# Decoder layer with self-attention, cross-attention and a quantised gated feed-forward network

A Trainium2 kernel in raw Bass, and a series of changes to it. Each change is traced through the code, then its result is given.

The kernel runs one decoder layer over B batches of 128 tokens, as a software pipeline whose attention slots work on up to five consecutive batches and whose feed-forward slots work on up to six. Each engine has its own program: `sp` issues the loads and stores, PE does the matmuls and transposes into PSUM, ACT does exponentials, SiLU and evacuations, and the vector engine and Pool do reductions, scaling and elementwise work. The first and last slots are written out with a subset of stages, and `Fori` loops cover the full slots between them, but for `ffn_slot(2, 1)`, which is written out; `at(half, u, back)` turns a slot into a batch index and a buffer parity. Order between instructions comes from counting semaphores: `done` waits until a producer has finished batch j, and `free` waits until an earlier batch has released a buffer. The stores wait on `y_out_ready`, which Pool raises once per batch in `add_residual`.

## The inputs

The reference program's inputs, by name, type and shape:

~~~text
x: float32 [8, 128, 256]
ctx_2048: float32 [8, 128, 256]
mask_BxS2_bk0: bool [8, 128]
L0_attn_Wq: float32 [256, 256]
L0_attn_bq: float32 [256]
L0_attn_Wk: float32 [256, 64]
L0_attn_bk: float32 [64]
L0_attn_Wv: float32 [256, 64]
L0_attn_bv: float32 [64]
L0_attn_Wo: float32 [64, 256]
L0_attn_bo: float32 [256]
L0_ffn_w_gate_up: float32 [1408, 256]
L0_ffn_w_down: float32 [256, 704]
~~~

## The kernel

This version passes the check below. Parts that the changes do not touch are left out, as marked.

~~~python
from contextlib import ExitStack
import numpy as np
import concourse.bass as bass
from concourse import mybir
F32 = mybir.dt.float32
F32R = mybir.dt.float32r
BF16 = mybir.dt.bfloat16
I16 = mybir.dt.int16
U8 = mybir.dt.uint8
ALU = mybir.AluOpType
ACT = mybir.ActivationFunctionType
AX = mybir.AxisListType
N_Q, N_KV = 16, 4
LN_EPS = 1e-5
QMAX = 127.0
Q_EPS = 1e-8
MASKED = -1e30
ATTENTION = (0, 1, 2, 3, 4)
FFN = (0, 1, 2, 3, 4, 5)
def rope_table(tokens, d):
    inv_freq = (1.0 / np.float32(10000.0) ** (np.arange(d // 2, dtype=np.float32) * np.float32(2.0) / np.float32(d)))
    emb = np.arange(tokens, dtype=np.float32)[:, None] * inv_freq.astype(np.float32)[None, :]
    cos, sin = np.cos(emb), np.sin(emb)
    return np.concatenate([cos, cos, -sin, sin], axis=1).astype(np.float32)
def decoder_layer(nc, x, ctx_in, mask, Wq, bq, Wk, bk, Wv, bv, Wo, bo, w_gu, w_down, rope, out):
    B, T, D = x.shape
    P = 128
    G = N_Q // N_KV
    H = N_KV
    DH = D // N_Q
    CKV = H * DH
    DC = D // P
    FF = w_down.shape[1]
    WT = 2 * FF // P
    FH = FF // 2
    FC = -(-FF // P)
    FL = FF - (FC - 1) * P
    QKV = 3 * CKV
    W1_FIRST = 4
    SELF_SCALE = 1.0 / float(np.sqrt(np.float32(DH)))
    CROSS_SCALE = 1.0 / float(np.sqrt(np.float32(D)))
    assert T == P and B % 2 == 0 and 2 * FF % P == 0 and FH <= 512 and WT == B + 3
    with ExitStack() as stack:
        def sb(name, shape, dt=F32):
            return stack.enter_context(nc.sbuf_tensor(name, shape, dt))
# ... lines 46 to 148 left out
        bank = [stack.enter_context(nc.psum_tensor(f"bank{i}", [P, 512], F32)) for i in range(8)]
# ... lines 150 to 164 left out
        ps_d = bank[2]
        names = """waits_passed ident_zero ident_ready ident_b_ready causal_zero causal_ready const_ready pow_exp_ready
            wqkv_q wqkv_ready bias_q b_parts_ready excluded_ready any_valid_ready valid_psum valid_ready
            ln1_stats_done ln1_mv_done ln1_var_ready ln1_rstd_done ln1_ready exp_loaded b_step ln1_now_ready zeros_ready
# ... lines 169 to 183 left out
        s = {n: stack.enter_context(nc.semaphore(n)) for n in names}
        x_in_loaded = [stack.enter_context(nc.semaphore(f"x_in_loaded{i}")) for i in range(2)]
        ctx_loaded = [stack.enter_context(nc.semaphore(f"ctx_loaded{i}")) for i in range(2)]
        out_stored = [stack.enter_context(nc.semaphore(f"out_stored{i}")) for i in range(2)]
        def done(eng, name, j):
            eng.wait_ge(s[name], j + 1)
        def free(eng, name, j, back=1):
            if type(j) is int and j < back:
                return
            eng.wait_ge(s[name], j + 1 - back)
        def passed(eng):
            eng.sem_inc(s["waits_passed"], 1)
        def at(half, u, back):
            q = (u - back) // 2
            return 2 * half + (u - back), (u - back) % 2, half + q
        block = stack.enter_context(nc.Block())
        @block.sync
        def _(sp):
            def load_x(j, par):
                sp.dma_start(x_in[par][:, :], x[j]).then_inc(x_in_loaded[par], 16)
            def load_ctx(j, par):
                sp.dma_start(ctx_sb[par][:, :], ctx_in[j]).then_inc(ctx_loaded[par], 16)
            load_x(0, 0)
            sp.dma_start(wq_raw[:, :, :], Wq.rearrange("(c p) n -> p c n", p=P)).then_inc(s["wqkv_loaded"], 16)
            sp.dma_start(wk_raw[:, :, :], Wk.rearrange("(c p) n -> p c n", p=P)).then_inc(s["wqkv_loaded"], 16)
            sp.dma_start(wqkv[:, :, 2 * CKV:QKV], Wv.rearrange("(c p) n -> p c n", p=P)).then_inc(s["wqkv_loaded"], 16)
            sp.dma_start(b_raw[:, 0:D], bq.unsqueeze(0).to_broadcast([3, D])).then_inc(s["bias_loaded"], 16)
            sp.dma_start(b_raw[:, D:D + CKV], bk.unsqueeze(0).to_broadcast([3, CKV])).then_inc(s["bias_loaded"], 16)
            sp.dma_start(b_raw[:, D + CKV:D + 2 * CKV], bv.unsqueeze(0).to_broadcast([3, CKV])).then_inc(s["bias_loaded"], 16)
            load_x(1, 1)
            w1_tiles = w_gu.rearrange("(o p) n -> p o n", p=P)
            sp.dma_start(w1_raw[:, 0:W1_FIRST, :], w1_tiles[:, 0:W1_FIRST, :]).then_inc(s["w1_first_loaded"], 16)
            sp.dma_start(rope_sb[:, :], rope).then_inc(s["rope_loaded"], 16)
            sp.dma_start(resid[:, :, :], x.rearrange("b t d -> t b d")).then_inc(s["resid_loaded"], 16)
            sp.dma_start(mask_row[:, :], mask.rearrange("b t -> (b t)").unsqueeze(0)).then_inc(s["mask_loaded"], 16)
            sp.dma_start(wo_aug[0:CKV, :], Wo).then_inc(s["wo_loaded"], 16)
            sp.dma_start(wo_aug[CKV:CKV + 1, :], bo.unsqueeze(0)).then_inc(s["wo_loaded"], 16)
            sp.dma_start(w1_raw[:, W1_FIRST:WT, :], w1_tiles[:, W1_FIRST:WT, :]).then_inc(s["w1_loaded"], 16)
            load_ctx(0, 0)
            load_ctx(1, 1)
            sp.dma_start(w2_raw[:, :, :], w_down.rearrange("(c p) n -> p c n", p=P)).then_inc(s["w2_loaded"], 16)
            for j in (2, 3):
                free(sp, "xn1_ready", j, 2)
                load_x(j, j % 2)
            with sp.Fori(0, (B - 4) // 2) as half:
                for u in (0, 1):
                    j = 2 * half + u
                    sp.wait_ge(s["xn1_ready"], j + 3)
                    load_x(j + 4, u)
                    sp.wait_ge(s["readout_done"], j + 1)
                    load_ctx(j + 2, u)
            for j in (B - 2, B - 1):
                free(sp, "readout_done", j, 2)
                load_ctx(j, j % 2)
            with sp.Fori(0, B // 2) as half:
                for u in (0, 1):
                    j = 2 * half + u
                    done(sp, "y_out_ready", j)
                    sp.dma_start(out[j], resid[:, j, :]).then_inc(out_stored[u], 16)
            for u in (0, 1):
                sp.wait_ge(out_stored[u], 16 * (B // 2))
        @block.tensor
        def _(pe):
            def transpose_xn1(half, u):
                k, par, n = at(half, u, 0)
                o = 2 * k if type(k) is int and k < 3 else k + 3
                free(pe, "w1_lo_ready", o)
                done(pe, "xn1_ready", k)
                for c in range(DC):
                    last = nc.tensor.transpose(ps_lnw[:, c * T:(c + 1) * T], xn1[par][:, c * P:(c + 1) * P], ident[:, :])
                last.then_inc(s["xn1_transposed"], 1)
            def transpose_w1(o, par, k):
                free(pe, "w1_lo_ready", o)
                done(pe, "w1_q_ready", o)
                for c in range(DC):
                    last = nc.tensor.transpose(ps_lnw[:, D + c * P:D + (c + 1) * P],
                                               w1_q[par][:, c * P:(c + 1) * P], ident[:, :])
                last.then_inc(s["w1_transposed"], 1)
            def project(half, u):
                k, _, _ = at(half, u, 0)
                done(pe, "xn1_T_ready", k)
                nc.tensor.matmul(ps_qkv[:, 0:QKV], ones_b[:, :], b_parts[:, :], start=True, stop=False)
                for c in range(DC):
                    last = nc.tensor.matmul(ps_qkv[:, 0:QKV], xn1_T[:, c, :], wqkv[:, c, :],
                                            start=False, stop=c == DC - 1)
                last.then_inc(s["qkv_done"], 1)
            def transpose_qk(half, u):
                k, _, _ = at(half, u, 0)
                done(pe, "qk_ready", k)
                passed(pe)
                for i in range(2):
                    last = nc.tensor.transpose(ps_qkv[0:CKV, D + i * T:D + (i + 1) * T],
                                               qk_rot[:, i * CKV:(i + 1) * CKV], ident[:, :])
                last.then_inc(s["qk_transposed"], 1)
            def self_scores(half, u):
                j, par, _ = at(half, u, 0)
                nc.tensor.matmul(ps_s[:, :], ident_b[:, :], causal[:, :, :], start=True, stop=False)
                done(pe, "k_block_ready", j)
                nc.tensor.matmul(ps_s[:, :], qk_T[par][:, 0, :], k_block[par][:, :, :],
                                 start=False, stop=True).then_inc(s["scores_done"], 1)
            def transpose_p(half, u):
                j, par, _ = at(half, u, 1)
                done(pe, "p_ready", j)
                for h in range(H):
                    last = nc.tensor.transpose(ps_p[:, h * T:(h + 1) * T], p_self[par][:, h, :], ident[:, :])
                last.then_inc(s["p_transposed"], 1)
            def weigh_values(half, u):
                j, par, _ = at(half, u, 1)
                done(pe, "p_T_ready", j)
                free(pe, "x1_ready", j)
                for h in range(H):
                    last = nc.tensor.matmul(ps_y[:, h * (DH + 1):(h + 1) * (DH + 1)], p_self_T[:, h, :],
                                            v_ones[par][:, h, :], start=True, stop=True)
                last.then_inc(s["y_done"], 1)
            def transpose_y(half, u):
                j, _, _ = at(half, u, 2)
                done(pe, "y_ready", j)
                nc.tensor.transpose(ps_y[0:CKV + 1, YT0:YT0 + T], y_aug[:, :], ident[:, :]).then_inc(s["y_transposed"], 1)
            def project_out(half, u):
                j, _, _ = at(half, u, 2)
                done(pe, "y_T_ready", j)
                nc.tensor.matmul(ps_y[:, YO0:YO0 + D], y_T[:, :], wo_aug[:, :],
                                 start=True, stop=True).then_inc(s["attn_done"], 1)
            def transpose_xc(half, u):
                j, par, n = at(half, u, 3)
                done(pe, "xc_ready", j)
                pe.wait_ge(ctx_loaded[par], 16 * (n + 1))
                for c in range(DC):
                    nc.tensor.transpose(ps_xc[:, c * T:(c + 1) * T], xc[par][:, c * P:(c + 1) * P], ident[:, :])
                for c in range(DC):
                    last = nc.tensor.transpose(ps_xc[:, D + c * T:D + (c + 1) * T],
                                               ctx_sb[par][:, c * P:(c + 1) * P], ident[:, :])
                last.then_inc(s["xc_transposed"], 1)
            def cross_scores(half, u):
                j, _, _ = at(half, u, 3)
                done(pe, "xc_T_ready", j)
                nc.tensor.matmul(ps_c[:, 0:T], big_row[0:1, :], excluded[0:1, bass.ds(j * T, T)], start=True, stop=False)
                for c in range(DC):
                    last = nc.tensor.matmul(ps_c[:, 0:T], xc_T[:, c, :], xc_T[:, DC + c, :],
                                            start=False, stop=c == DC - 1)
                last.then_inc(s["cross_scores_done"], 1)
            def transpose_cross_p(half, u):
                j, par, _ = at(half, u, 4)
                done(pe, "cross_p_ready", j)
                nc.tensor.transpose(ps_r[:, 0:T], p_cross[par][:, :], ident[:, :]).then_inc(s["cross_p_transposed"], 1)
            def readout(half, u):
                j, par, _ = at(half, u, 4)
                done(pe, "cross_p_T_ready", j)
                nc.tensor.matmul(ps_r[:, D:2 * D], p_cross_T[:, :], ctx_sb[par][:, :],
                                 start=True, stop=True).then_inc(s["readout_done"], 1)
            def attention_slot(half, u, stages=ATTENTION, tiles=()):
                if 2 in stages:
                    transpose_y(half, u)
                if 4 in stages:
                    transpose_cross_p(half, u)
                if 0 in stages:
                    transpose_xn1(half, u)
                if 2 in stages:
                    project_out(half, u)
                if 0 in stages:
                    project(half, u)
                if 3 in stages:
                    transpose_xc(half, u)
                if 1 in stages:
                    transpose_p(half, u)
                for o, par in tiles:
                    transpose_w1(o, par, half)
                if 0 in stages:
                    transpose_qk(half, u)
                if 4 in stages:
                    readout(half, u)
                if 3 in stages:
                    cross_scores(half, u)
                if 1 in stages:
                    weigh_values(half, u)
                if 0 in stages:
                    self_scores(half, u)
            def ps16(ps):
                return ps[:, :].bitcast(BF16)
            pe.wait_ge(s["ident_ready"], 1)
            pe.wait_ge(s["wqkv_ready"], 1)
            pe.wait_ge(s["wqkv_loaded"], 48)
            pe.wait_ge(s["const_ready"], 3)
            pe.wait_ge(s["b_parts_ready"], 1)
            pe.wait_ge(s["ident_b_ready"], 1)
            pe.wait_ge(s["causal_ready"], 1)
            attention_slot(0, 0, (0,), [(0, 0), (1, 1)])
            attention_slot(0, 1, (0, 1), [(2, 0), (3, 1)])
            pe.wait_ge(s["excluded_ready"], 1)
            nc.tensor.matmul(ps_r[:, 0:B], ones[0:1, :], any_valid[0:1, :], start=True, stop=True).then_inc(s["valid_psum"], 1)
            pe.wait_ge(s["wo_loaded"], 32)
            attention_slot(1, 0, (0, 1, 2), [(4, 0), (5, 1)])
            attention_slot(1, 1, (0, 1, 2, 3), [(6, 0)])
            pe.wait_ge(s["valid_ready"], 1)
            with pe.Fori(2, B // 2) as half:
                for u in (0, 1):
                    attention_slot(half, u, tiles=[(2 * half + u + 3, 1 - u)])
            attention_slot(B // 2, 0, (1, 2, 3, 4))
            attention_slot(B // 2, 1, (2, 3, 4))
            pe.wait_ge(s["w2_int_ready"], DC)
            for c in range(DC):
                for f in range(FC):
                    n = P if f < FC - 1 else FL
                    last = nc.tensor.transpose(ps16(ps_w2[c])[0:n, f * P:(f + 1) * P],
                                               w2_int[:, c, f * P:f * P + n].bitcast(BF16), ident_b[:, :])
            last.then_inc(s["w2_transposed"], 1)
            pe.wait_ge(s["w2_diag_ready"], 1)
            nc.tensor.matmul(ps_w2_row[:, 0:D], ones[:, :], w2_diag[:, :, :],
                             start=True, stop=True).then_inc(s["w2_row_done"], 1)
            def transpose_x(half, u):
                k, par, _ = at(half, u, 0)
                done(pe, "x_int_ready", k)
                for c in range(DC):
                    last = nc.tensor.transpose(ps16(ps_x)[:, c * T:(c + 1) * T],
                                               x_int[par][:, c * P:(c + 1) * P].bitcast(BF16), ident_b[:, :])
                last.then_inc(s["x_transposed"], 1)
            def gate_up(half, u):
                j, _, _ = at(half, u, 1)
                done(pe, "x_T_ready", j)
                for banks, side, emptied, signal in ((ps_gate, 0, "gate_ready", "gate_done"),
                                                     (ps_up, FF, "up_ready", "up_done")):
                    free(pe, emptied, j)
                    for c in range(DC):
                        for w in (w1_hi, w1_lo):
# ... lines 408 to 413 left out
            def transpose_h(half, u):
# ... lines 415 to 417 left out
                for f in range(FC):
                    n = P if f < FC - 1 else FL
                    last = nc.tensor.transpose(ps16(ps_h)[0:n, f * T:(f + 1) * T],
                                               h_int[:, f * P:f * P + n].bitcast(BF16), ident_b[:, :])
                last.then_inc(s["h_transposed"], 1)
            def down(half, u):
                j, _, _ = at(half, u, 4)
                free(pe, "ffn_ready", j)
                done(pe, "h_T_ready", j)
                for f in range(FC):
                    n = P if f < FC - 1 else FL
                    last = nc.tensor.matmul(ps_d[:, 0:D], h_T[0:n, f, :], w2_T[0:n, f, :],
                                            start=f == 0, stop=f == FC - 1)
                last.then_inc(s["down_done"], 1)
            def ffn_slot(half, u, stages=FFN):
                if 1 in stages:
                    gate_up(half, u)
                if 3 in stages:
                    transpose_h(half, u)
                if 0 in stages:
                    transpose_x(half, u)
                if 4 in stages:
                    down(half, u)
# ... lines 441 to 446 left out
            attention_slot(B // 2 + 1, 1, (4,))
            ffn_slot(1, 0, (0, 1, 2))
            ffn_slot(1, 1, (0, 1, 2, 3))
            ffn_slot(2, 0, (0, 1, 2, 3, 4))
            ffn_slot(2, 1)
            with pe.Fori(3, B // 2) as half:
                for u in (0, 1):
                    ffn_slot(half, u)
            ffn_slot(B // 2, 0, (1, 2, 3, 4, 5))
            ffn_slot(B // 2, 1, (2, 3, 4, 5))
            ffn_slot(B // 2 + 1, 0, (3, 4, 5))
            ffn_slot(B // 2 + 1, 1, (4, 5))
            ffn_slot(B // 2 + 2, 0, (5,))
        @block.scalar
        def _(act):
            def evacuate_xn1(half, u):
                k, _, _ = at(half, u, 0)
                done(act, "xn1_transposed", k)
                nc.scalar.copy(xn1_T[:, :, :], ps_lnw[:, 0:D].rearrange("p (c t) -> p c t", c=DC)).then_inc(s["xn1_T_ready"], 1)
            def upper_w1(o):
                done(act, "w1_transposed", o)
                nc.scalar.copy(w1_hi[:, :, bass.ds(o * P, P)],
                               ps_lnw[:, D:2 * D].rearrange("p (c t) -> p c t", c=DC)).then_inc(s["w1_hi_ready"], 1)
            def evacuate_qk(half, u):
                k, par, _ = at(half, u, 0)
                done(act, "qk_transposed", k)
                nc.scalar.copy(qk_T[par][:, :, :], ps_qkv[0:CKV, D:2 * D].rearrange("p (i t) -> p i t", i=2)).then_inc(s["qk_T_ready"], 1)
            def exp_self(half, u):
                j, par, _ = at(half, u, 1)
                done(act, "shifted_ready", j)
                nc.scalar.activation(p_self[par][:, :, :], s_shifted[:, :, :], ACT.Exp, scale=SELF_SCALE).then_inc(s["p_ready"], 1)
            def evacuate_p(half, u):
                j, _, _ = at(half, u, 1)
                done(act, "p_transposed", j)
                nc.scalar.copy(p_self_T[:, :, :], ps_p[:, :].rearrange("p (h t) -> p h t", h=H)).then_inc(s["p_T_ready"], 1)
            def evacuate_y(half, u):
                j, _, _ = at(half, u, 2)
                done(act, "y_transposed", j)
                nc.scalar.copy(y_T[:, :], ps_y[0:CKV + 1, YT0:YT0 + T]).then_inc(s["y_T_ready"], 1)
# ... lines 486 to 491 left out
            def evacuate_xc(half, u):
                j, _, _ = at(half, u, 3)
                done(act, "xc_transposed", j)
                nc.scalar.copy(xc_T[:, :, :], ps_xc[:, :].rearrange("p (c t) -> p c t", c=2 * DC)).then_inc(s["xc_T_ready"], 1)
# ... lines 496 to 500 left out
            def evacuate_cross_p(half, u):
                j, _, _ = at(half, u, 4)
                done(act, "cross_p_transposed", j)
                nc.scalar.copy(p_cross_T[:, :], ps_r[:, 0:T]).then_inc(s["cross_p_T_ready"], 1)
            def quantise_w1(o, par):
                done(act, "w1_inv_ready", o)
                free(act, "w1_q_ready", o, 2)
                nc.scalar.mul(w1_int[par][:, :], w1_raw[:, o, :], w1_inv[par][:, 0:1]).then_inc(s["w1_int_ready"], 1)
            def attention_slot(half, u, stages=ATTENTION, tiles=()):
                if 2 in stages:
                    evacuate_y(half, u)
                if 4 in stages:
                    evacuate_cross_p(half, u)
                if 0 in stages:
                    evacuate_xn1(half, u)
                for o, par in tiles:
                    quantise_w1(o, par)
                if 1 in stages:
                    exp_self(half, u)
                if 3 in stages:
                    evacuate_xc(half, u)
                for o, par in tiles:
                    upper_w1(o)
                if 0 in stages:
                    evacuate_qk(half, u)
                if 1 in stages:
                    evacuate_p(half, u)
                if 2 in stages:
                    centre(half, u)
                if 3 in stages:
                    exp_cross(half, u)
# ... lines 532 to 555 left out
            def silu_gate(half, u):
                j, par, _ = at(half, u, 1)
                done(act, "gate_done", j)
                for i in range(2):
                    last = nc.scalar.activation(gate[par][:, i, :], ps_gate[i][:, 0:FH], ACT.Silu, scale=x_scale[par][:, 0:1])
                last.then_inc(s["gate_ready"], 1)
            def evacuate_up(half, u):
                j, par, _ = at(half, u, 1)
# ... lines 564 to 567 left out
            def quantise_x(half, u):
                j, par, _ = at(half, u, 0)
                done(act, "x_inv_ready", j)
                nc.scalar.mul(x_int[par][:, :], xn3[par][:, :], x_inv[par][:, 0:1]).then_inc(s["x_int_ready"], 1)
            def ffn_slot(half, u, stages=FFN):
                if 1 in stages:
                    evacuate_x(half, u)
                if 3 in stages:
                    quantise_h(half, u)
                if 1 in stages:
                    silu_gate(half, u)
                if 0 in stages:
                    quantise_x(half, u)
                if 1 in stages:
                    evacuate_up(half, u)
# ... lines 583 to 585 left out
            attention_slot(B // 2 + 1, 1, (4,))
            ffn_slot(1, 0, (0, 1, 2))
            ffn_slot(1, 1, (0, 1, 2, 3))
            ffn_slot(2, 0, (0, 1, 2, 3, 4))
            ffn_slot(2, 1)
            with act.Fori(3, B // 2) as half:
                for u in (0, 1):
                    ffn_slot(half, u)
            ffn_slot(B // 2, 0, (1, 2, 3, 4, 5))
            ffn_slot(B // 2, 1, (2, 3, 4, 5))
            ffn_slot(B // 2 + 1, 0, (3, 4, 5))
            ffn_slot(B // 2 + 1, 1, (4, 5))
            ffn_slot(B // 2 + 2, 0, (5,))
        @block.vector
        def _(dve):
            def broadcast(ap, n):
                return ap.unsqueeze(2).to_broadcast([ap.shape[0], ap.shape[1], n])
            nc.vector.memset(ones[:, :], 1.0).then_inc(s["const_ready"], 1)
            nc.vector.memset(ones_b[:, :], 1.0).then_inc(s["const_ready"], 1)
            nc.vector.memset(big_row[:, :], -MASKED).then_inc(s["const_ready"], 1)
            nc.vector.memset(pow_exp[:, :], -0.5).then_inc(s["pow_exp_ready"], 1)
            nc.vector.memset(y_aug[:, :], 1.0)
            for i in range(2):
                last = nc.vector.memset(v_ones[i][:, :, :], 1.0)
            last.then_inc(s["zeros_ready"], 1)
            def stats_1(first, n):
                dve.wait_ge(s["ln1_stats_done"], n)
                for j in range(first, n):
                    last = nc.vector.bn_aggr(ln1_mv[:, j, :], ln1_stats[:, j, :])
                last.then_inc(s["ln1_mv_done"], 1)
                dve.wait_ge(s["ln1_mv_done"], 1 if first == 0 else 2)
                nc.vector.tensor_scalar(ln1_negmean[:, first:n], ln1_mv[:, first:n, 0], -1.0, None, ALU.mult)
                nc.vector.tensor_scalar(ln1_var[:, first:n], ln1_mv[:, first:n, 1], LN_EPS, None, ALU.add).then_inc(s["ln1_var_ready"], 1)
            for j in range(2):
                dve.wait_ge(x_in_loaded[j], 16)
                nc.vector.bn_stats(ln1_stats[:, j, :], x_in[j][:, :]).then_inc(s["ln1_stats_done"], 1)
            stats_1(0, 2)
            dve.wait_ge(s["wqkv_loaded"], 48)
            for c in range(DC):
                for h in range(H):
                    last = nc.vector.tensor_reduce(
                        wqkv[:, c, h * DH:(h + 1) * DH].rearrange("p (t f) -> p f t", t=2),
                        wq_raw[:, c, h * G * DH:(h + 1) * G * DH].rearrange("p (g f t) -> p f t g", g=G, t=2),
                        AX.X, ALU.add)
                last = nc.vector.tensor_copy(wqkv[:, c, CKV:2 * CKV].rearrange("p (h t f) -> p h t f", h=H, t=2),
                                             wk_raw[:, c, :].rearrange("p (h f t) -> p h t f", h=H, t=2))
# ... lines 632 to 642 left out
            for i in range(2):
                dve.wait_ge(s["b_step"], 2 * i + 1)
                nc.vector.tensor_copy(b_upper[:, :], rests[i][:, :]).then_inc(s["b_step"], 1)
                dve.wait_ge(s["b_step"], 2 * i + 2)
                nc.vector.tensor_tensor(rests[i + 1][:, :], rests[i][:, :], b_upper[:, :], ALU.subtract).then_inc(s["b_step"], 1)
            dve.wait_ge(s["ident_ready"], 1)
            nc.vector.tensor_scalar(b_sum[:, :], b_qkv[:, :], ident[0:3, 0:1], None, ALU.mult).then_inc(s["b_step"], 1)
            dve.wait_ge(s["b_step"], 6)
            nc.vector.scalar_tensor_tensor(b_sum[:, :], b_rest[0][:, :], ident[0:3, 1:2], b_sum[:, :], ALU.mult, ALU.add).then_inc(s["b_step"], 1)
            dve.wait_ge(s["b_step"], 7)
            nc.vector.scalar_tensor_tensor(b_parts[:, :], b_rest[1][:, :], ident[0:3, 2:3], b_sum[:, :],
                                           ALU.mult, ALU.add).then_inc(s["b_parts_ready"], 1)
            nc.vector.tensor_copy(ident_b[:, :], ident[:, :]).then_inc(s["ident_b_ready"], 1)
            cos_hf = rope_sb[:, 0:DH].unsqueeze(1).to_broadcast([P, 2 * H, DH])
            sin_thf = rope_sb[:, DH:2 * DH].rearrange("p (t f) -> p t f", t=2)
            heads = ps_qkv[:, 0:2 * CKV].rearrange("p (h d) -> p h d", d=DH)
            swapped = ps_qkv[:, 0:2 * CKV].rearrange("p (h t f) -> p t h f", t=2, f=DH // 2)
            rs = rot_sin[:, :].rearrange("p (h t f) -> p t h f", t=2, f=DH // 2)
            def rotate(half, u):
                k, par, _ = at(half, u, 0)
                done(dve, "qkv_done", k)
                nc.vector.tensor_tensor(rot_cos[:, :].rearrange("p (h d) -> p h d", d=DH), heads, cos_hf,
                                        ALU.mult).then_inc(s["rot_cos_done"], 1)
                for t in range(2):
                    last = nc.vector.tensor_tensor(rs[:, t], swapped[:, 1 - t],
# ... lines 668 to 674 left out
            def shift_scores(half, u):
                j, _, _ = at(half, u, 1)
                done(dve, "scores_done", j)
                nc.vector.tensor_reduce(s_negmax[:, :], scores, AX.X, ALU.max, negate=True).then_inc(s["negmax_done"], 1)
                done(dve, "negmax_done", j)
                free(dve, "p_ready", j)
                nc.vector.tensor_tensor(s_shifted[:, :, :], scores, broadcast(s_negmax[:, :], T), ALU.add).then_inc(s["shifted_ready"], 1)
            def normalise_y(half, u):
# ... lines 683 to 696 left out
            def cross_max(half, u):
# ... lines 698 to 700 left out
                done(dve, "cross_scores_done", j)
                nc.vector.tensor_reduce(c_negmax[:, :], ps_c[:, 0:T], AX.X, ALU.max, negate=True).then_inc(s["cross_negmax_done"], 1)
                done(dve, "cross_negmax_done", j)
                nc.vector.tensor_scalar(c_bias[:, :], c_negmax[:, :], c_scale[par][:, 0:1], None, ALU.mult).then_inc(s["cross_bias_ready"], 1)
# ... lines 705 to 714 left out
            def scale_w1(o, par):
                nc.vector.tensor_reduce(w1_amax[:, :], w1_raw[:, o, :], AX.X, ALU.max,
                                        apply_absolute_value=True).then_inc(s["w1_amax_done"], 1)
                done(dve, "w1_amax_done", o)
                free(dve, "w1_q_ready", o, 2)
# ... lines 720 to 726 left out
            def attention_slot(half, u, stages=ATTENTION, tiles=()):
                for o, par in tiles:
                    scale_w1(o, par)
                if 1 in stages:
                    shift_scores(half, u)
                if 0 in stages:
                    rotate(half, u)
                if 2 in stages:
                    residual_1(half, u)
                for o, par in tiles:
                    lower_w1(o)
                if 4 in stages:
                    residual_2(half, u)
                if 3 in stages:
                    cross_max(half, u)
                if 1 in stages:
                    normalise_y(half, u)
# ... lines 744 to 766 left out
            dve.wait_ge(s["w2_loaded"], 16)
            nc.vector.tensor_reduce(w2_amax[:, :], w2_raw[:, :, :], AX.X, ALU.max, apply_absolute_value=True).then_inc(s["w2_amax_done"], 1)
            dve.wait_ge(s["w2_amax_done"], 1)
            nc.vector.tensor_scalar(w2_scale[:, :], w2_amax[:, :], 1.0 / QMAX, Q_EPS, ALU.mult, ALU.max).then_inc(s["w2_scale_done"], 1)
            dve.wait_ge(s["w2_scale_done"], 1)
            nc.vector.reciprocal(w2_inv[:, :], w2_scale[:, :]).then_inc(s["w2_inv_ready"], 1)
            for c in range(DC):
                last = nc.vector.tensor_scalar(w2_diag[:, c, :], ident[:, :], w2_scale[:, c:c + 1], None, ALU.mult)
            last.then_inc(s["w2_diag_ready"], 1)
            attention_slot(B // 2, 0, (1, 2, 3, 4))
# ... lines 777 to 785 left out
            def stats_3(half, u):
                k, _, _ = at(half, u, 0)
                nc.vector.bn_stats(ln3_stats[:, :], resid[:, k, :]).then_inc(s["ln3_stats_done"], 1)
# ... lines 789 to 797 left out
            def normalise_3(half, u):
                k, par, _ = at(half, u, 0)
                done(dve, "ln3_rstd_ready", k)
                nc.vector.tensor_scalar(xn3[par][:, :], resid[:, k, :], ln3_mv[:, 0:1], ln3_rstd[par][:, 0:1],
                                        ALU.subtract, ALU.mult).then_inc(s["xn3_ready"], 1)
                done(dve, "xn3_ready", k)
                nc.vector.tensor_reduce(x_amax[:, :], xn3[par][:, :], AX.X, ALU.max, apply_absolute_value=True).then_inc(s["x_amax_done"], 1)
            def keep_x_scale(half, u):
                j, par, _ = at(half, u, 2)
                done(dve, "x_scale_done", j)
                nc.vector.tensor_copy(x_scale_h[par][:, :], x_scale[par][:, :]).then_inc(s["x_scale_h_ready"], 1)
            def scale_x(half, u):
                k, par, _ = at(half, u, 0)
                done(dve, "x_amax_done", k)
                free(dve, "gate_ready", k, 2)
                nc.vector.tensor_scalar(x_scale[par][:, :], x_amax[:, :], 1.0 / QMAX, Q_EPS, ALU.mult, ALU.max).then_inc(s["x_scale_done"], 1)
            def invert_x_scale(half, u):
                k, par, _ = at(half, u, 0)
                done(dve, "x_scale_done", k)
                nc.vector.reciprocal(x_inv[par][:, :], x_scale[par][:, :]).then_inc(s["x_inv_ready"], 1)
            def scale_h(half, u):
                j, par, _ = at(half, u, 2)
                done(dve, "hid_ready", j)
                nc.vector.tensor_reduce(h_amax[:, :], hid[par][:, :], AX.X, ALU.max, apply_absolute_value=True).then_inc(s["h_amax_done"], 1)
                done(dve, "x_scale_h_ready", j)
                done(dve, "h_amax_done", j)
                nc.vector.tensor_scalar(h_max_scaled[:, :], h_amax[:, :], x_scale_h[par][:, 0:1], None, ALU.mult).then_inc(s["h_max_done"], 1)
                done(dve, "h_max_done", j)
                nc.vector.tensor_scalar(h_scale[par][:, :], h_max_scaled[:, :], 1.0 / QMAX, Q_EPS, ALU.mult, ALU.max).then_inc(s["h_scale_done"], 1)
            def invert_h_scale(half, u):
                j, par, _ = at(half, u, 3)
                done(dve, "h_scale_done", j)
                nc.vector.reciprocal(h_inv[:, :], h_scale[par][:, :]).then_inc(s["h_inv_done"], 1)
            def factor_h(half, u):
                j, par, _ = at(half, u, 3)
                done(dve, "h_inv_done", j)
                nc.vector.tensor_tensor(h_factor[par][:, :], h_inv[:, :], x_scale_h[par][:, :], ALU.mult).then_inc(s["h_factor_ready"], 1)
            def evacuate_h(half, u):
                j, par, _ = at(half, u, 4)
                free(dve, "ffn_ready", j, 2)
                nc.vector.tensor_copy(h_scale_d[par][:, :], h_scale[par][:, :]).then_inc(s["h_scale_d_ready"], 1)
                free(dve, "down_done", j)
                done(dve, "h_transposed", j)
                src = ps_h[:, :].bitcast(I16)
                nc.vector.tensor_copy(h_T[:, 0:FC - 1, :], src[:, 0:(FC - 1) * T].rearrange("p (f t) -> p f t", t=T))
                nc.vector.tensor_copy(h_T[0:FL, FC - 1, :], src[0:FL, (FC - 1) * T:FC * T]).then_inc(s["h_T_ready"], 1)
            def scale_down(half, u):
                j, par, _ = at(half, u, 5)
                done(dve, "down_done", j)
                done(dve, "h_scale_d_ready", j)
                free(dve, "y_out_ready", j, 2)
                nc.vector.scalar_tensor_tensor(ffn[par][:, :], ps_d[:, 0:D], h_scale_d[par][:, 0:1], w2_scale_row[:, :],
                                               ALU.mult, ALU.mult).then_inc(s["ffn_ready"], 1)
            def ffn_slot(half, u, stages=FFN):
                if 0 in stages:
                    stats_3(half, u)
                if 3 in stages:
                    invert_h_scale(half, u)
                if 0 in stages:
                    mean_var_3(half, u)
                if 3 in stages:
                    factor_h(half, u)
                if 0 in stages:
                    var_eps_3(half, u)
                if 4 in stages:
                    evacuate_h(half, u)
                if 2 in stages:
                    keep_x_scale(half, u)
                if 0 in stages:
                    normalise_3(half, u)
                    scale_x(half, u)
                if 5 in stages:
                    scale_down(half, u)
                if 0 in stages:
                    invert_x_scale(half, u)
                if 2 in stages:
                    scale_h(half, u)
# ... lines 875 to 878 left out
            attention_slot(B // 2 + 1, 1, (4,))
            ffn_slot(1, 0, (0, 1, 2))
            ffn_slot(1, 1, (0, 1, 2, 3))
            ffn_slot(2, 0, (0, 1, 2, 3, 4))
            ffn_slot(2, 1)
            with dve.Fori(3, B // 2) as half:
                for u in (0, 1):
                    ffn_slot(half, u)
            ffn_slot(B // 2, 0, (1, 2, 3, 4, 5))
            ffn_slot(B // 2, 1, (2, 3, 4, 5))
            ffn_slot(B // 2 + 1, 0, (3, 4, 5))
            ffn_slot(B // 2 + 1, 1, (4, 5))
            ffn_slot(B // 2 + 2, 0, (5,))
        @block.gpsimd
        def _(pool):
            nc.gpsimd.memset(ident[:, :], 0.0).then_inc(s["ident_zero"], 1)
            pool.wait_ge(s["ident_zero"], 1)
            nc.gpsimd.affine_select(out=ident[:, :], in_=ident[:, :], compare_op=ALU.not_equal, fill=1.0, base=0,
                                    pattern=[[-1, P]], channel_multiplier=1).then_inc(s["ident_ready"], 1)
            nc.gpsimd.memset(causal[:, :, :], 0.0).then_inc(s["causal_zero"], 1)
            pool.wait_ge(s["causal_zero"], 1)
            nc.gpsimd.affine_select(out=causal[:, :, :], in_=causal[:, :, :], compare_op=ALU.is_ge, fill=MASKED, base=0,
                                    pattern=[[0, H], [-1, T]], channel_multiplier=1).then_inc(s["causal_ready"], 1)
            nc.gpsimd.memset(head_block[:, :, :], 1.0).then_inc(s["head_rows"], 1)
            pool.wait_ge(s["head_rows"], 1)
# ... lines 904 to 940 left out
            def attention_slot(half, u, stages=ATTENTION, tiles=()):
                if 0 in stages:
                    norm_1(half, u)
                if 3 in stages:
                    rstd_2(half, u)
                for o, par in tiles:
                    rescale_w1(o, par)
                if 0 in stages:
                    block_keys(half, u)
# ... lines 950 to 966 left out
            def hidden(half, u):
                j, par, _ = at(half, u, 2)
                done(pool, "up_ready", j)
                free(pool, "h_int_ready", j, 2)
                nc.gpsimd.tensor_tensor(hid[par][:, :].rearrange("p (i f) -> p i f", i=2), gate[par][:, :, :], up[par][:, :, :],
                                        ALU.mult).then_inc(s["hid_ready"], 1)
            def add_residual(half, u):
                j, par, n = at(half, u, 5)
                done(pool, "ffn_ready", j)
                nc.gpsimd.tensor_tensor(resid[:, j, :], ffn[par][:, :], resid[:, j, :], ALU.add).then_inc(s["y_out_ready"], 1)
            def ffn_slot(half, u, stages=FFN):
                if 0 in stages:
                    rstd_3(half, u)
                if 2 in stages:
                    hidden(half, u)
                if 5 in stages:
                    add_residual(half, u)
# ... lines 984 to 986 left out
            attention_slot(B // 2 + 1, 1, (4,))
            ffn_slot(1, 0, (0, 1, 2))
            ffn_slot(1, 1, (0, 1, 2, 3))
            ffn_slot(2, 0, (0, 1, 2, 3, 4))
            ffn_slot(2, 1)
            with pool.Fori(3, B // 2) as half:
                for u in (0, 1):
                    ffn_slot(half, u)
            ffn_slot(B // 2, 0, (1, 2, 3, 4, 5))
            ffn_slot(B // 2, 1, (2, 3, 4, 5))
            ffn_slot(B // 2 + 1, 0, (3, 4, 5))
            ffn_slot(B // 2 + 1, 1, (4, 5))
            ffn_slot(B // 2 + 2, 0, (5,))
_INS = ["x", "ctx_2048", "mask_BxS2_bk0", "L0_attn_Wq", "L0_attn_bq", "L0_attn_Wk", "L0_attn_bk", "L0_attn_Wv",
        "L0_attn_bv", "L0_attn_Wo", "L0_attn_bo", "L0_ffn_w_gate_up", "L0_ffn_w_down"]
def kernel(**inputs):
    import numpy as _np
    import concourse.bacc as _bacc
    from concourse import mybir as _mybir
    from concourse.bass_utils import run_bass_kernel_spmd as _run
    nc = _bacc.Bacc("TRN2", target_bir_lowering=False, num_devices=1)
    arrays, args = {}, []
    for name in _INS:
        a = _np.ascontiguousarray(inputs[name])
        arrays[f"in_{name}"] = a
        args.append(nc.dram_tensor(f"in_{name}", a.shape, _mybir.dt.from_np(a.dtype), kind="ExternalInput").ap())
    B, T, D = inputs["x"].shape
    a = rope_table(T, D // N_Q)
    arrays["rope"] = a
    args.append(nc.dram_tensor("rope", a.shape, _mybir.dt.from_np(a.dtype), kind="ExternalInput").ap())
    args.append(nc.dram_tensor("out_x", (B, T, D), _mybir.dt.float32, kind="ExternalOutput").ap())
    decoder_layer(nc, *args)
    return _run(nc, [arrays], core_ids=[0]).results[0]["out_x"]
~~~

## The check

Each version is built for the chip and then run in the instruction-level simulator with its race detector on. The run must end, and the outputs must be finite and agree with the reference within bounds. A version can fail by a data race (a PSUM bank conflict among them), a semaphore race, a deadlock, NaN or inf, wrong values, a read of memory that it has not written, or a refusal by the build. The simulator fills memory that was never written with NaN and refuses most reads of bytes that still belong to an earlier tile.

## Change 1, to the kernel above

~~~diff
--- before.py
+++ after.py
@@ -456,7 +456,6 @@
             ffn_slot(B // 2, 1, (2, 3, 4, 5))
             ffn_slot(B // 2 + 1, 0, (3, 4, 5))
             ffn_slot(B // 2 + 1, 1, (4, 5))
-            ffn_slot(B // 2 + 2, 0, (5,))
         @block.scalar
         def _(act):
             def evacuate_xn1(half, u):
@@ -595,7 +594,6 @@
             ffn_slot(B // 2, 1, (2, 3, 4, 5))
             ffn_slot(B // 2 + 1, 0, (3, 4, 5))
             ffn_slot(B // 2 + 1, 1, (4, 5))
-            ffn_slot(B // 2 + 2, 0, (5,))
         @block.vector
         def _(dve):
             def broadcast(ap, n):
@@ -834,7 +832,6 @@
                 nc.vector.tensor_tensor(h_factor[par][:, :], h_inv[:, :], x_scale_h[par][:, :], ALU.mult).then_inc(s["h_factor_ready"], 1)
             def evacuate_h(half, u):
                 j, par, _ = at(half, u, 4)
-                free(dve, "ffn_ready", j, 2)
                 nc.vector.tensor_copy(h_scale_d[par][:, :], h_scale[par][:, :]).then_inc(s["h_scale_d_ready"], 1)
                 free(dve, "down_done", j)
                 done(dve, "h_transposed", j)
@@ -888,7 +885,6 @@
             ffn_slot(B // 2, 1, (2, 3, 4, 5))
             ffn_slot(B // 2 + 1, 0, (3, 4, 5))
             ffn_slot(B // 2 + 1, 1, (4, 5))
-            ffn_slot(B // 2 + 2, 0, (5,))
         @block.gpsimd
         def _(pool):
             nc.gpsimd.memset(ident[:, :], 0.0).then_inc(s["ident_zero"], 1)
@@ -996,7 +992,6 @@
             ffn_slot(B // 2, 1, (2, 3, 4, 5))
             ffn_slot(B // 2 + 1, 0, (3, 4, 5))
             ffn_slot(B // 2 + 1, 1, (4, 5))
-            ffn_slot(B // 2 + 2, 0, (5,))
 _INS = ["x", "ctx_2048", "mask_BxS2_bk0", "L0_attn_Wq", "L0_attn_bq", "L0_attn_Wk", "L0_attn_bk", "L0_attn_Wv",
         "L0_attn_bv", "L0_attn_Wo", "L0_attn_bo", "L0_ffn_w_gate_up", "L0_ffn_w_down"]
 def kernel(**inputs):
~~~

The change deletes the closing call `ffn_slot(B // 2 + 2, 0, (5,))` from the four compute engines and the wait `free(dve, "ffn_ready", j, 2)` from `evacuate_h`. Two things are to be checked: whether `h_scale_d[par]` is overwritten only after the `scale_down` two batches earlier has read it, and whether `y_out_ready` still reaches every count that the store loop on `sp` waits for.

In the drain, `ffn_slot(B // 2 + 1, 0, (3, 4, 5))` runs `scale_down` for j = B - 3, par 1, which reads `h_scale_d[1]` as its per-partition scalar. Stages 0 and 2 are absent, so no printed vector call follows it in that slot. `ffn_slot(B // 2 + 1, 1, (4, 5))` then opens with `evacuate_h` for j = B - 1, par 1 again, and its first instruction is now the copy into `h_scale_d[1]`. The deleted wait asked for `ffn_ready` at B - 2, the increment of that `scale_down`. Slots with stage 2 end in `scale_h`, whose `h_amax_done` wait covers the read; here no wait stands between read and write, which is a data race. The Trainium skill's VectorE page measures stale data on one queue only for a read after a write, so the detector's rule is what is shown to break here; harm on a chip is not.

Stage 5 starts at slot (2, 1) with batch 0 and now ends at batch B - 2. `y_out_ready` stops at B - 1 while `sp` waits for B, a deadlock as well. That shows only when everything has come to rest, after the copy.

Verdict: it fails with a data race.

Result: the version failed with a data race.

~~~text
RaceCondition: Single-core race (core 0)
WRITE(h_scale_d1) without proper synchronization with prior op READ(h_scale_d1) which is DVE instruction #375, but this WRITE is only synchronized with DVE instructions through #370.
Prior Instruction I-1913 : DVE TensorScalarPtr wait:S[y_out_ready]>=4 out=[dt.float32@ffn1_set:[[256, 128], [1, 256]]] in=[dt.float32@bank2_set:[[512, 128], [1, 256]], dt.float32@h_scale_d1_set:[[1, 128], [1, 1]], dt.float32@w2_scale_row_set:[[256, 128], [1, 256]]] op0=AluOpType.mult reverse0=False op1=AluOpType.mult reverse1=False apply_transpose=False is_tensor_scalar_addr=False is_scalar_tensor_tensor=True is_tensor_tensor_scan=False negate_second_output=False  update:S[ffn_ready]++1
[cut]
~~~

## Change 2, to the kernel above

This one passes the check and is taken as given; some later changes start from it.

~~~diff
--- before.py
+++ after.py
@@ -259,6 +259,10 @@
                     last = nc.tensor.transpose(ps_lnw[:, D + c * P:D + (c + 1) * P],
                                                w1_q[par][:, c * P:(c + 1) * P], ident[:, :])
                 last.then_inc(s["w1_transposed"], 1)
+            def keep_warm(k, n):
+                if type(k) is int and k < 4:
+                    for _ in range(n):
+                        nc.tensor.matmul(ps_c[:, :], ident_b[:, :], causal[:, :, :], start=True, stop=True)
             def project(half, u):
                 k, _, _ = at(half, u, 0)
                 done(pe, "xn1_T_ready", k)
@@ -341,6 +345,7 @@
                 if 2 in stages:
                     project_out(half, u)
                 if 0 in stages:
+                    keep_warm(2 * half + u, 1)
                     project(half, u)
                 if 3 in stages:
                     transpose_xc(half, u)
@@ -348,12 +353,15 @@
                     transpose_p(half, u)
                 for o, par in tiles:
                     transpose_w1(o, par, half)
+                keep_warm(2 * half + u, 3)
                 if 0 in stages:
                     transpose_qk(half, u)
                 if 4 in stages:
                     readout(half, u)
                 if 3 in stages:
                     cross_scores(half, u)
+                if 0 in stages and 3 not in stages:
+                    keep_warm(2 * half + u, 6)
                 if 1 in stages:
                     weigh_values(half, u)
                 if 0 in stages:
@@ -365,8 +373,6 @@
             pe.wait_ge(s["wqkv_loaded"], 48)
             pe.wait_ge(s["const_ready"], 3)
             pe.wait_ge(s["b_parts_ready"], 1)
-            pe.wait_ge(s["ident_b_ready"], 1)
-            pe.wait_ge(s["causal_ready"], 1)
             attention_slot(0, 0, (0,), [(0, 0), (1, 1)])
             attention_slot(0, 1, (0, 1), [(2, 0), (3, 1)])
             pe.wait_ge(s["excluded_ready"], 1)
@@ -616,6 +622,8 @@
                 dve.wait_ge(s["ln1_mv_done"], 1 if first == 0 else 2)
                 nc.vector.tensor_scalar(ln1_negmean[:, first:n], ln1_mv[:, first:n, 0], -1.0, None, ALU.mult)
                 nc.vector.tensor_scalar(ln1_var[:, first:n], ln1_mv[:, first:n, 1], LN_EPS, None, ALU.add).then_inc(s["ln1_var_ready"], 1)
+            dve.wait_ge(s["ident_ready"], 1)
+            nc.vector.tensor_copy(ident_b[:, :], ident[:, :]).then_inc(s["ident_b_ready"], 1)
             for j in range(2):
                 dve.wait_ge(x_in_loaded[j], 16)
                 nc.vector.bn_stats(ln1_stats[:, j, :], x_in[j][:, :]).then_inc(s["ln1_stats_done"], 1)
@@ -652,7 +660,6 @@
             dve.wait_ge(s["b_step"], 7)
             nc.vector.scalar_tensor_tensor(b_parts[:, :], b_rest[1][:, :], ident[0:3, 2:3], b_sum[:, :],
                                            ALU.mult, ALU.add).then_inc(s["b_parts_ready"], 1)
-            nc.vector.tensor_copy(ident_b[:, :], ident[:, :]).then_inc(s["ident_b_ready"], 1)
             cos_hf = rope_sb[:, 0:DH].unsqueeze(1).to_broadcast([P, 2 * H, DH])
             sin_thf = rope_sb[:, DH:2 * DH].rearrange("p (t f) -> p t f", t=2)
             heads = ps_qkv[:, 0:2 * CKV].rearrange("p (h d) -> p h d", d=DH)
~~~

## Change 3, on top of change 2

~~~diff
--- before.py
+++ after.py
@@ -345,7 +345,6 @@
                 if 2 in stages:
                     project_out(half, u)
                 if 0 in stages:
-                    keep_warm(2 * half + u, 1)
                     project(half, u)
                 if 3 in stages:
                     transpose_xc(half, u)
@@ -369,10 +368,15 @@
             def ps16(ps):
                 return ps[:, :].bitcast(BF16)
             pe.wait_ge(s["ident_ready"], 1)
+            pe.wait_ge(s["ident_b_ready"], 1)
+            pe.wait_ge(s["causal_ready"], 1)
+            keep_warm(0, 14)
             pe.wait_ge(s["wqkv_ready"], 1)
             pe.wait_ge(s["wqkv_loaded"], 48)
             pe.wait_ge(s["const_ready"], 3)
             pe.wait_ge(s["b_parts_ready"], 1)
+            pe.wait_ge(s["ident_b_ready"], 1)
+            pe.wait_ge(s["causal_ready"], 1)
             attention_slot(0, 0, (0,), [(0, 0), (1, 1)])
             attention_slot(0, 1, (0, 1), [(2, 0), (3, 1)])
             pe.wait_ge(s["excluded_ready"], 1)
@@ -622,8 +626,6 @@
                 dve.wait_ge(s["ln1_mv_done"], 1 if first == 0 else 2)
                 nc.vector.tensor_scalar(ln1_negmean[:, first:n], ln1_mv[:, first:n, 0], -1.0, None, ALU.mult)
                 nc.vector.tensor_scalar(ln1_var[:, first:n], ln1_mv[:, first:n, 1], LN_EPS, None, ALU.add).then_inc(s["ln1_var_ready"], 1)
-            dve.wait_ge(s["ident_ready"], 1)
-            nc.vector.tensor_copy(ident_b[:, :], ident[:, :]).then_inc(s["ident_b_ready"], 1)
             for j in range(2):
                 dve.wait_ge(x_in_loaded[j], 16)
                 nc.vector.bn_stats(ln1_stats[:, j, :], x_in[j][:, :]).then_inc(s["ln1_stats_done"], 1)
@@ -660,6 +662,7 @@
             dve.wait_ge(s["b_step"], 7)
             nc.vector.scalar_tensor_tensor(b_parts[:, :], b_rest[1][:, :], ident[0:3, 2:3], b_sum[:, :],
                                            ALU.mult, ALU.add).then_inc(s["b_parts_ready"], 1)
+            nc.vector.tensor_copy(ident_b[:, :], ident[:, :]).then_inc(s["ident_b_ready"], 1)
             cos_hf = rope_sb[:, 0:DH].unsqueeze(1).to_broadcast([P, 2 * H, DH])
             sin_thf = rope_sb[:, DH:2 * DH].rearrange("p (t f) -> p t f", t=2)
             heads = ps_qkv[:, 0:2 * CKV].rearrange("p (h d) -> p h d", d=DH)
~~~

The change replaces the `keep_warm` call before `project` with fourteen matmuls at PE start, waits on `ident_b_ready` and `causal_ready` before and after them, and returns the `ident_b` copy behind `b_parts`. Two things are to be checked: whether the vector engine reaches that copy without needing a PE signal, and whether `ps_c` holds nothing still needed whenever a `keep_warm` matmul writes it.

The returned copy stands directly behind the instruction that signals `b_parts_ready`, with no wait between. In the version it starts from, PE issues nothing before `pe.wait_ge(s["b_parts_ready"], 1)`, so the vector code up to that signal cannot need a PE increment. This stretch only loses the early copy and its wait; `dve.wait_ge(s["ident_ready"], 1)` ahead of `b_sum` still covers the read of `ident`. Pool reaches `causal_ready` after waiting only on its own `ident_zero` and `causal_zero`. Both PE waits are therefore met, and the second pair asks for the same counts of 1.

`keep_warm` emits only for k < 4: fourteen matmuls at the start, three in each of slots 0 to 3, and six in slots 0 to 2, where stage 3 is absent. The first `cross_scores` is in slot 3, j = 0, behind that slot's three. PE's `Fori` starts at half = 2, so k is 4 or more from there on. The Trainium skill's TensorE page has matmuls complete in program order; `cross_scores` opens with `start=True`, and `cross_max` waits for `cross_scores_done`. No score is overwritten.

Verdict: it passes the check.

Result: the version passed the check.

## Change 4, on top of change 2

~~~diff
--- before.py
+++ after.py
@@ -369,6 +369,9 @@
             def ps16(ps):
                 return ps[:, :].bitcast(BF16)
             pe.wait_ge(s["ident_ready"], 1)
+            pe.wait_ge(s["ident_b_ready"], 1)
+            pe.wait_ge(s["causal_ready"], 1)
+            keep_warm(0, 14)
             pe.wait_ge(s["wqkv_ready"], 1)
             pe.wait_ge(s["wqkv_loaded"], 48)
             pe.wait_ge(s["const_ready"], 3)
@@ -660,6 +663,7 @@
             dve.wait_ge(s["b_step"], 7)
             nc.vector.scalar_tensor_tensor(b_parts[:, :], b_rest[1][:, :], ident[0:3, 2:3], b_sum[:, :],
                                            ALU.mult, ALU.add).then_inc(s["b_parts_ready"], 1)
+            nc.vector.tensor_copy(ident_b[:, :], ident[:, :]).then_inc(s["ident_b_ready"], 1)
             cos_hf = rope_sb[:, 0:DH].unsqueeze(1).to_broadcast([P, 2 * H, DH])
             sin_thf = rope_sb[:, DH:2 * DH].rearrange("p (t f) -> p t f", t=2)
             heads = ps_qkv[:, 0:2 * CKV].rearrange("p (h d) -> p h d", d=DH)
~~~

The change adds PE waits on `ident_b_ready` and `causal_ready` followed by `keep_warm(0, 14)`, and adds an `ident_b` copy after `b_parts` while the earlier copy stays. Two things are to be checked: whether `ps_c` holds nothing still needed when the fourteen matmuls write it, and whether every write of `ident_b` is ordered against the PE matmuls that read it.

`keep_warm(0, 14)` is the first thing PE issues, and each of its matmuls writes `ps_c` with `start=True, stop=True`. `cross_scores` first runs in `attention_slot(1, 1, (0, 1, 2, 3))`, with j = 0. It opens with its own `start=True` on `ps_c[:, 0:T]`, and `cross_max` reads those columns after `cross_scores_done`. The fourteen matmuls overwrite no score.

`ident_b` now has two vector writes. The early copy, ahead of the first `bn_stats`, raises `ident_b_ready` to 1 and, together with `causal_ready`, releases PE into fourteen matmuls that read `ident_b`. The second copy follows the `b_parts` instruction with no wait. `keep_warm` carries no `then_inc`, and PE's first increment, `xn1_transposed`, stands behind `pe.wait_ge(s["b_parts_ready"], 1)`, so no PE count can tell the vector engine that those reads have ended. The second write of `ident_b` is unordered against the PE reads, which is a data race. Both copies write the same identity values from `ident`, so the second write changes no byte of `ident_b`; the detector's ordering rule is what breaks.

Verdict: it fails with a data race.

Result: the version failed with a data race.

~~~text
RaceCondition: Single-core race (core 0)
WRITE(ident_b) without proper synchronization with prior op READ(ident_b) which is PE instruction #14, but this WRITE is only synchronized with PE instructions through #0.
Prior Instruction I-178 :  PE Matmult out=[dt.float32@bank2_set:[[512, 128], [1, 512]]] in=[dt.bfloat16@causal_set:[[512, 128], [1, 512]], dt.bfloat16@ident_b_set:[[128, 128], [1, 128]]] start_tensor_calc=True stop_tensor_calc=True tile_size=(128, 128) tile_position=(0, 0) 
Current Instruction I-1281 : DVE TensorCopy out=[dt.bfloat16@ident_b_set:[[128, 128], [1, 128]]] in=[dt.float32@ident_set:[[128, 128], [1, 128]]]  update:S[ident_b_ready]++1
~~~

## Change 5, to the kernel above

~~~diff
--- before.py
+++ after.py
@@ -456,7 +456,6 @@
             ffn_slot(B // 2, 1, (2, 3, 4, 5))
             ffn_slot(B // 2 + 1, 0, (3, 4, 5))
             ffn_slot(B // 2 + 1, 1, (4, 5))
-            ffn_slot(B // 2 + 2, 0, (5,))
         @block.scalar
         def _(act):
             def evacuate_xn1(half, u):
@@ -595,7 +594,6 @@
             ffn_slot(B // 2, 1, (2, 3, 4, 5))
             ffn_slot(B // 2 + 1, 0, (3, 4, 5))
             ffn_slot(B // 2 + 1, 1, (4, 5))
-            ffn_slot(B // 2 + 2, 0, (5,))
         @block.vector
         def _(dve):
             def broadcast(ap, n):
@@ -809,7 +807,6 @@
             def scale_x(half, u):
                 k, par, _ = at(half, u, 0)
                 done(dve, "x_amax_done", k)
-                free(dve, "gate_ready", k, 2)
                 nc.vector.tensor_scalar(x_scale[par][:, :], x_amax[:, :], 1.0 / QMAX, Q_EPS, ALU.mult, ALU.max).then_inc(s["x_scale_done"], 1)
             def invert_x_scale(half, u):
                 k, par, _ = at(half, u, 0)
@@ -888,7 +885,6 @@
             ffn_slot(B // 2, 1, (2, 3, 4, 5))
             ffn_slot(B // 2 + 1, 0, (3, 4, 5))
             ffn_slot(B // 2 + 1, 1, (4, 5))
-            ffn_slot(B // 2 + 2, 0, (5,))
         @block.gpsimd
         def _(pool):
             nc.gpsimd.memset(ident[:, :], 0.0).then_inc(s["ident_zero"], 1)
@@ -996,7 +992,6 @@
             ffn_slot(B // 2, 1, (2, 3, 4, 5))
             ffn_slot(B // 2 + 1, 0, (3, 4, 5))
             ffn_slot(B // 2 + 1, 1, (4, 5))
-            ffn_slot(B // 2 + 2, 0, (5,))
 _INS = ["x", "ctx_2048", "mask_BxS2_bk0", "L0_attn_Wq", "L0_attn_bq", "L0_attn_Wk", "L0_attn_bk", "L0_attn_Wv",
         "L0_attn_bv", "L0_attn_Wo", "L0_attn_bo", "L0_ffn_w_gate_up", "L0_ffn_w_down"]
 def kernel(**inputs):
~~~

The change deletes the closing call `ffn_slot(B // 2 + 2, 0, (5,))` from the four compute engines and the wait `free(dve, "gate_ready", k, 2)` from `scale_x`. Two things are to be checked: whether stage 5 still runs for every batch so that `y_out_ready` meets each wait on `sp`, and whether `x_scale[par]` is rewritten only after `silu_gate` has read its earlier value.

`add_residual` raises `y_out_ready` once per stage-5 slot, with j = 2 * half + u - 5. The first such slot, (2, 1), gives batch 0; with the closing call gone, the last, (B // 2 + 1, 1), gives batch B - 2. That makes B - 1 increments, while the final store waits for B, so `sp` would park for good. This shows only at the end of the program.

`ffn_slot(1, 1, (0, 1, 2, 3))` comes much earlier. There `scale_x` has k = 3, par 1, and rewrites `x_scale[1]`. Batch 1's value is read by ACT's `silu_gate` in slot (1, 0), once PE's `gate_done` reaches 2. The deleted wait asked for `gate_ready` at 2, which is that read's own signal. `x_amax_done` and `xn3_ready` are raised by the vector engine's own instructions. `ln3_rstd_ready`, by its name, comes from Pool's `rstd_3`, which stands ahead of `hidden` for batch 1 in this slot. The preceding `scale_h` waited for `hid_ready` at 1, which leads back through `hidden` to `up_ready` of batch 0 only. The write can pass ACT while it still waits for `gate_done`: a data race on `x_scale[1]`, and on a chip batch 1 could take batch 3's scale.

Verdict: it fails with a data race.

Result: the version failed with a data race.

~~~text
RaceCondition: Single-core race (core 0)
WRITE(x_scale1) without proper synchronization with prior op READ(x_scale1) which is Activation instruction #115, but this WRITE is only synchronized with Activation instructions through #112.
Prior Instruction I-1080 : ACT Activation out=[dt.float32@gate1_set+352:[[704, 128], [1, 352]]] in=[dt.float32@bank3_set:[[512, 128], [1, 352]], 0, dt.float32@x_scale1_set:[[1, 128], [1, 1]], 0] func=ActivationFunctionType.Silu  update:S[gate_ready]++1
[cut]
~~~
